# Product-network kernel: delta and linear matmuls moved from fp32 to split high/low float32r operands, with a new regrouping layout and step order

A Trainium2 kernel in raw Bass, reviewed for correctness before it was run.

## The reference

~~~python
import numpy as np
import jax
import jax.numpy as jnp
def _softmax(x, axis=-1):
    return jax.nn.softmax(x, axis=axis)
def _gelu(x):
    return jax.nn.gelu(x, approximate=True)
def _silu(x):
    return jax.nn.silu(x)
def _sigmoid(x):
    return jax.nn.sigmoid(x)
def _layernorm(x, axis=-1, eps=1e-05):
    m = jnp.mean(x, axis=axis, keepdims=True)
    v = jnp.var(x, axis=axis, keepdims=True)
    return (x - m) / jnp.sqrt(v + eps)
def _scatter_add(tgt, idx, src, axis=0):
    return tgt.at[idx].add(src)
def _segment_sum(src, seg, n):
    return jax.ops.segment_sum(src, seg, n)
kernel_name = 'mk_rec_standalone_d1_rec_r8_e2d238'
def setup_inputs(seed: int=0):
    np.random.seed(seed)
    _w = jnp.asarray
    def _rec_inputs():
        import jax
        import jax.numpy as jnp
        _rk = jax.random.key(seed)
        r_inputs = jnp.stack([jax.random.randint(jax.random.fold_in(jax.random.fold_in(_rk, 1), 0), (2048,), 0, 99999, jnp.int32), jax.random.randint(jax.random.fold_in(jax.random.fold_in(_rk, 1), 1), (2048,), 0, 12499, jnp.int32), jax.random.randint(jax.random.fold_in(jax.random.fold_in(_rk, 1), 2), (2048,), 4, 99997, jnp.int32), jax.random.randint(jax.random.fold_in(jax.random.fold_in(_rk, 1), 3), (2048,), 2, 99997, jnp.int32), jax.random.randint(jax.random.fold_in(jax.random.fold_in(_rk, 1), 4), (2048,), 1, 99988, jnp.int32), jax.random.randint(jax.random.fold_in(jax.random.fold_in(_rk, 1), 5), (2048,), 1, 99996, jnp.int32), jax.random.randint(jax.random.fold_in(jax.random.fold_in(_rk, 1), 6), (2048,), 12, 99997, jnp.int32), jax.random.randint(jax.random.fold_in(jax.random.fold_in(_rk, 1), 7), (2048,), 17, 99995, jnp.int32), jax.random.randint(jax.random.fold_in(jax.random.fold_in(_rk, 1), 8), (2048,), 0, 99998, jnp.int32), jax.random.randint(jax.random.fold_in(jax.random.fold_in(_rk, 1), 9), (2048,), 0, 99998, jnp.int32), jax.random.randint(jax.random.fold_in(jax.random.fold_in(_rk, 1), 10), (2048,), 3, 99993, jnp.int32), jax.random.randint(jax.random.fold_in(jax.random.fold_in(_rk, 1), 11), (2048,), 0, 99993, jnp.int32), jax.random.randint(jax.random.fold_in(jax.random.fold_in(_rk, 1), 12), (2048,), 1, 99988, jnp.int32), jax.random.randint(jax.random.fold_in(jax.random.fold_in(_rk, 1), 13), (2048,), 0, 99997, jnp.int32), jax.random.randint(jax.random.fold_in(jax.random.fold_in(_rk, 1), 14), (2048,), 3, 99993, jnp.int32), jax.random.randint(jax.random.fold_in(jax.random.fold_in(_rk, 1), 15), (2048,), 10, 99994, jnp.int32), jax.random.randint(jax.random.fold_in(jax.random.fold_in(_rk, 1), 16), (2048,), 10, 99998, jnp.int32), jax.random.randint(jax.random.fold_in(jax.random.fold_in(_rk, 1), 17), (2048,), 18, 99979, jnp.int32), jax.random.randint(jax.random.fold_in(jax.random.fold_in(_rk, 1), 18), (2048,), 1, 99996, jnp.int32), jax.random.randint(jax.random.fold_in(jax.random.fold_in(_rk, 1), 19), (2048,), 6, 99987, jnp.int32), jax.random.randint(jax.random.fold_in(jax.random.fold_in(_rk, 1), 20), (2048,), 6, 12500, jnp.int32), jax.random.randint(jax.random.fold_in(jax.random.fold_in(_rk, 1), 21), (2048,), 2, 12500, jnp.int32), jax.random.randint(jax.random.fold_in(jax.random.fold_in(_rk, 1), 22), (2048,), 7, 12498, jnp.int32), jax.random.randint(jax.random.fold_in(jax.random.fold_in(_rk, 1), 23), (2048,), 2, 99999, jnp.int32), jax.random.randint(jax.random.fold_in(jax.random.fold_in(_rk, 1), 24), (2048,), 29, 99990, jnp.int32), jax.random.randint(jax.random.fold_in(jax.random.fold_in(_rk, 1), 25), (2048,), 10, 99986, jnp.int32)], axis=1)
        return r_inputs
    r_inputs = _rec_inputs()
    def _L0_rec_setup():
        import jax, jax.numpy as jnp
        import numpy as np
        N_FEAT = 26
        VOCAB = 12500
        EMBED = 64
        OUT = 256
        BATCH = 2048
        key = jax.random.key(seed)
        ks = jax.random.split(key, 9)
        inputs = jax.random.randint(ks[0], (BATCH, N_FEAT), 0, VOCAB)
        tables = jax.random.normal(ks[1], (N_FEAT, VOCAB, EMBED), dtype=jnp.float32) * 0.05
        lin_w = jax.random.normal(ks[2], (N_FEAT * EMBED, OUT), dtype=jnp.float32) * 0.02
        lin_b = jnp.zeros((OUT,), dtype=jnp.float32)
        inner_w = jax.random.normal(ks[3], (OUT, N_FEAT), dtype=jnp.float32)
        w1 = jax.random.normal(ks[4], (OUT * 2, 32), dtype=jnp.float32) * 0.05
        b1 = jnp.zeros((32,), dtype=jnp.float32)
        w2 = jax.random.normal(ks[5], (32, 1), dtype=jnp.float32) * 0.1
        b2 = jnp.zeros((1,), dtype=jnp.float32)
        return {'inputs': inputs, 'tables': tables, 'lin_w': lin_w, 'lin_b': lin_b, 'inner_w': inner_w, 'w1': w1, 'b1': b1, 'w2': w2, 'b2': b2}
    _L0_rec_all = _L0_rec_setup()
    _L0_rec_in = {k: v for k, v in _L0_rec_all.items() if k in ('tables', 'lin_w', 'lin_b', 'inner_w', 'w1', 'b1', 'w2', 'b2')}
    del _L0_rec_all
    return {'r_inputs': r_inputs, 'L0_rec_tables': _L0_rec_in['tables'], 'L0_rec_lin_w': _L0_rec_in['lin_w'], 'L0_rec_lin_b': _L0_rec_in['lin_b'], 'L0_rec_inner_w': _L0_rec_in['inner_w'], 'L0_rec_w1': _L0_rec_in['w1'], 'L0_rec_b1': _L0_rec_in['b1'], 'L0_rec_w2': _L0_rec_in['w2'], 'L0_rec_b2': _L0_rec_in['b2']}
def reference(r_inputs, L0_rec_tables, L0_rec_lin_w, L0_rec_lin_b, L0_rec_inner_w, L0_rec_w1, L0_rec_b1, L0_rec_w2, L0_rec_b2):
    import jax
    import jax.numpy as jnp
    def _L0_rec_ref(inputs, tables, lin_w, lin_b, inner_w, w1, b1, w2, b2):
        import jax, jax.numpy as jnp
        import numpy as np
        N_FEAT = 26
        VOCAB = 12500
        EMBED = 64
        OUT = 256
        BATCH = 2048
        B = inputs.shape[0]
        emb = tables[jnp.arange(N_FEAT)[None, :], inputs]
        flat = emb.reshape(B, N_FEAT * EMBED)
        lz = flat @ lin_w + lin_b
        delta = jnp.einsum('bfe,of->boe', emb, inner_w)
        lp = jnp.sqrt(jnp.sum(delta * delta, axis=-1))
        prod_out = jnp.concatenate([lz, lp], axis=1)
        h = jax.nn.relu(prod_out @ w1 + b1)
        return jax.nn.sigmoid(h @ w2 + b2)
    y = _L0_rec_ref(r_inputs, L0_rec_tables, L0_rec_lin_w, L0_rec_lin_b, L0_rec_inner_w, L0_rec_w1, L0_rec_b1, L0_rec_w2, L0_rec_b2)
    return y
_drawn_inputs = setup_inputs
def setup_inputs(seed=0):
    import zlib
    import numpy as np
    out = dict(_drawn_inputs(seed))
    spreads = {'L0_rec_lin_b': (0.0, 2.0), 'L0_rec_b1': (0.0, 2.0)}
    factors = {'L0_rec_tables': 26.32, 'L0_rec_lin_w': 64.0, 'L0_rec_w1': 36.2, 'L0_rec_inner_w': 8.0}
    for name, (base, spread) in spreads.items():
        noise = np.random.default_rng([zlib.crc32(name.encode()), seed]).standard_normal(out[name].shape)
        drawn = base * np.exp(spread * noise) if base else spread * noise
        out[name] = jnp.asarray(drawn.astype(out[name].dtype))
    for name, factor in factors.items():
        out[name] = (out[name] * factor).astype(out[name].dtype)
    return out
~~~

## The kernel before

This version passed the check below.

~~~python
import concourse.bass as bass
from concourse import mybir
from contextlib import ExitStack
def product_network_kernel(
    nc: bass.Bass,
    r_inputs: bass.AP,
    tables: bass.AP,
    lin_w: bass.AP,
    lin_b: bass.AP,
    inner_w: bass.AP,
    w1: bass.AP,
    b1: bass.AP,
    w2: bass.AP,
    b2: bass.AP,
    out: bass.AP,
):
    fp32 = mybir.dt.float32
    i32 = mybir.dt.int32
    u32 = mybir.dt.uint32
    ALU = mybir.AluOpType
    ACT = mybir.ActivationFunctionType
    AX_X = mybir.AxisListType.X
    B, F = r_inputs.shape
    _, V, E = tables.shape
    O = inner_w.shape[0]
    HID = w1.shape[1]
    P = 128
    TILES = B // P
    RG = 32
    Q = P // RG
    R = F * Q
    EG = E // Q
    OH = O // P
    BANK = 512
    GRP = BANK // P
    GRPS = EG // GRP
    PAIRS = Q // 2
    STEPS = OH * GRPS * PAIRS
    STEP_COLS = 2 * BANK
    CHUNKS = 4
    CH_STEPS = STEPS // CHUNKS
    CH_COLS = CH_STEPS * STEP_COLS
    GATHER = 16 * F
    LIN_AT = STEPS // GRPS
    table_rows = tables.rearrange("f v e -> (f v) e")
    idx_dram = r_inputs.rearrange("(p t) f -> p (t f)", p=P)
    out_dram = out.rearrange("(p t) o -> p (t o)", p=P)
    lin_dram = lin_w.rearrange("(r g) o -> r g o", g=EG)
    ctx = ExitStack()
    with ctx:
        def sb(name, shape, dt=fp32):
            return ctx.enter_context(nc.sbuf_tensor(name, shape, dt))
        def sem(name):
            return ctx.enter_context(nc.semaphore(name))
        idx_raw = sb("idx_raw", [P, TILES * F], i32)
        idx_lim = sb("idx_lim", [P, TILES * F])
        idx_neg = sb("idx_neg", [P, TILES * F])
        idx_row = sb("idx_row", [P, TILES, F], u32)
        feat_row = sb("feat_row", [P, TILES * F], i32)
        idx_stage = sb("idx_stage", [P, 2, F], u32)
        emb = [sb(f"emb{s}", [P, F, E]) for s in range(2)]
        embT = [sb(f"embT{s}", [R, EG, P]) for s in range(2)]
        embG = [sb(f"embG{s}", [P, EG, P]) for s in range(2)]
        squares = sb("squares", [P, CHUNKS, CH_COLS])
        part_sum = sb("part_sum", [P, CHUNKS, P])
        sq_sum = sb("sq_sum", [P, OH, P])
        lp = sb("lp", [P, 2, OH, P])
        hid = sb("hid", [HID + 1, 2, P])
        y_all = sb("y_all", [P, TILES])
        y_sig = sb("y_sig", [P, TILES])
        ident = sb("ident", [P, P])
        inner_sb = sb("inner_sb", [P, OH, F])
        inner_rep = sb("inner_rep", [P, OH, Q, RG])
        innerT = sb("innerT", [P, OH, P])
        lin_sb = sb("lin_sb", [R, EG, O])
        linT = sb("linT", [P, 2, 2, OH, R])
        fold = sb("fold", [R, EG, HID])
        w1_sb = sb("w1_sb", [P, 2 * OH, HID])
        lin_b_sb = sb("lin_b_sb", [P, OH])
        b1_sb = sb("b1_sb", [HID, 1])
        hid_bias = sb("hid_bias", [HID, 1])
        w2_sb = sb("w2_sb", [HID + 1, 1])
        delta = [ctx.enter_context(nc.psum_tensor(f"delta{i}", [P, STEP_COLS], fp32)) for i in range(2)]
        turned = [ctx.enter_context(nc.psum_tensor(f"turned{i}", [P, BANK], fp32)) for i in range(2)]
        head = [ctx.enter_context(nc.psum_tensor(f"head{i}", [P, BANK], fp32)) for i in range(2)]
        pre_h = [head[s][0:HID, 0:P] for s in range(2)]
        y_ps = [head[s][:, P:P + 1] for s in range(2)]
        bias_ps = head[0][0:HID, 0:1]
        idx_loaded = sem("idx_loaded")
        inner_loaded = sem("inner_loaded")
        lin_loaded = sem("lin_loaded")
        small_loaded = sem("small_loaded")
        feat_ready = sem("feat_ready")
        ident_ready = sem("ident_ready")
        ident_zero = sem("ident_zero")
        idx_limited = sem("idx_limited")
        idx_based = sem("idx_based")
        rows_ready = sem("rows_ready")
        rep_zeroed = sem("rep_zeroed")
        rep_ready = sem("rep_ready")
        inner_turned = sem("inner_turned")
        innerT_ready = sem("innerT_ready")
        lin_turned = sem("lin_turned")
        linT_ready = sem("linT_ready")
        fold_done = sem("fold_done")
        fold_ready = sem("fold_ready")
        bias_done = sem("bias_done")
        bias_ready = sem("bias_ready")
        ones_ready = sem("ones_ready")
        staged = sem("staged")
        gather_begun = sem("gather_begun")
        gathered = [sem(f"gathered{s}") for s in range(2)]
        tile_turned = sem("tile_turned")
        embT_ready = sem("embT_ready")
        regrouped = [[sem(f"regrouped{s}_{m}") for m in range(2)] for s in range(2)]
        delta_done = sem("delta_done")
        squared = sem("squared")
        chunk_summed = sem("chunk_summed")
        half_summed = sem("half_summed")
        lp_ready = sem("lp_ready")
        linear_done = sem("linear_done")
        pre_h_done = sem("pre_h_done")
        hid_ready = sem("hid_ready")
        y_done = sem("y_done")
        y_kept = sem("y_kept")
        sig_ready = sem("sig_ready")
        out_stored = sem("out_stored")
        block = ctx.enter_context(nc.Block())
        @block.sync
        def _(sp):
            sp.dma_start(idx_raw[:, :], idx_dram).then_inc(idx_loaded, 16)
            sp.dma_start(inner_sb[:, :, :], inner_w.rearrange("(p h) f -> p h f", h=OH)).then_inc(inner_loaded, 16)
            sp.dma_start(w1_sb[:, :, :].rearrange("p (c h) n -> p c h n", h=OH),
                         w1.rearrange("(c p h) n -> p c h n", p=P, h=OH)).then_inc(small_loaded, 16)
            sp.dma_start(lin_b_sb[:, :], lin_b.rearrange("(p h) -> p h", h=OH)).then_inc(small_loaded, 16)
            sp.dma_start(b1_sb[:, :], b1.rearrange("(p o) -> p o", o=1)).then_inc(small_loaded, 16)
            sp.dma_start(w2_sb[0:HID, :], w2).then_inc(small_loaded, 16)
            sp.dma_start(w2_sb[HID:HID + 1, :], b2.rearrange("(p o) -> p o", o=1)).then_inc(small_loaded, 16)
            sp.dma_start(lin_sb[:, :, :], lin_dram).then_inc(lin_loaded, 16)
            def regroup_tile(j, s, first_use):
                t = j * 2 + s
                for m in range(2):
                    sp.wait_ge(embT_ready, t * GRPS + (m + 1) * GRPS // 2)
                    if m == 0 and not first_use:
                        sp.wait_ge(delta_done, t * STEPS - STEPS)
                    for q in range(Q):
                        half = slice(m * EG // 2, (m + 1) * EG // 2)
                        sp.dma_start(embG[s][q * RG:q * RG + F, half, :],
                                     embT[s][q::Q, half, :]).then_inc(regrouped[s][m], 16)
            regroup_tile(0, 0, True)
            regroup_tile(0, 1, True)
            with sp.Fori(1, TILES // 2) as j:
                regroup_tile(j, 0, False)
                regroup_tile(j, 1, False)
            sp.wait_ge(sig_ready, 1)
            sp.dma_start(out_dram, y_sig[:, :]).then_inc(out_stored, 16)
            sp.wait_ge(out_stored, 16)
        @block.gpsimd
        def _(pool):
            nc.gpsimd.iota(feat_row[:, :].rearrange("p (t f) -> p t f", f=F), [[0, TILES], [V, F]],
                           base=0, channel_multiplier=0).then_inc(feat_ready, 1)
            nc.gpsimd.memset(ident[:, :], 0.0).then_inc(ident_zero, 1)
            pool.wait_ge(ident_zero, 1)
            nc.gpsimd.affine_select(out=ident[:, :], in_=ident[:, :], compare_op=ALU.not_equal, fill=1.0,
                                    base=0, pattern=[[-1, P]], channel_multiplier=1).then_inc(ident_ready, 1)
            def gather_tile(j, s, first_use):
                pool.wait_ge(staged, j * 2 + (s + 1))
                if not first_use:
                    pool.wait_ge(tile_turned, (j * 2 + s - 1) * GRPS)
                pool.sem_inc(gather_begun, 1)
                for f in range(F):
                    nc.gpsimd.indirect_dma_start(
                        emb[s][:, f, :], None, table_rows,
                        bass.IndirectOffsetOnAxis(ap=idx_stage[:, s, f:f + 1], axis=0)).then_inc(gathered[s], 16)
            gather_tile(0, 0, True)
            gather_tile(0, 1, True)
            with pool.Fori(1, TILES // 2) as j:
                gather_tile(j, 0, False)
                gather_tile(j, 1, False)
        @block.tensor
        def _(pe):
            pe.wait_ge(ident_ready, 1)
            pe.wait_ge(rep_ready, 1)
            for h in range(OH):
                last = nc.tensor.transpose(turned[0][:, h * P:(h + 1) * P],
                                           inner_rep[:, h, :, :].rearrange("p q f -> p (q f)"), ident[:, :])
            last.then_inc(inner_turned, 1)
            pe.wait_ge(small_loaded, 16 * 5)
            for h in range(OH):
                last = nc.tensor.matmul(bias_ps, w1_sb[:, h, :], lin_b_sb[:, h:h + 1],
                                        start=(h == 0), stop=(h == OH - 1))
            last.then_inc(bias_done, 1)
            pe.wait_ge(lin_loaded, 16)
            def fold_products(i):
                pe.wait_ge(linT_ready, i + 1)
                for g in range(2):
                    for h in range(OH):
                        nc_last = nc.tensor.matmul(head[1][0:R, (2 * i + g) * HID:(2 * i + g + 1) * HID],
                                                   linT[:, i % 2, g, h, :], w1_sb[:, h, :],
                                                   start=(h == 0), stop=(h == OH - 1))
                nc_last.then_inc(fold_done, 1)
            for i in range(EG // 2):
                if i >= 2:
                    pe.wait_ge(linT_ready, i - 1)
                for g in range(2):
                    for h in range(OH):
                        c = (g * OH + h) * P
                        last = nc.tensor.transpose(delta[i % 2][:, c:c + R],
                                                   lin_sb[:, 2 * i + g, h::OH], ident[0:R, 0:R])
                last.then_inc(lin_turned, 1)
                if i >= 1:
                    fold_products(i - 1)
            fold_products(EG // 2 - 1)
            pe.wait_ge(fold_ready, 1)
            pe.wait_ge(bias_ready, 1)
            pe.wait_ge(innerT_ready, 1)
            def turn_tile(j, s):
                t = j * 2 + s
                pe.wait_ge(gathered[s], (j + 1) * GATHER)
                for k in range(GRPS):
                    if k >= 2:
                        pe.wait_ge(embT_ready, t * GRPS + (k - 1))
                    for g in range(GRP):
                        last = nc.tensor.transpose(
                            turned[k % 2][0:R, g * P:(g + 1) * P],
                            emb[s][:, :, :].rearrange("p f e -> p (f e)")[:, k * GRP + g::EG], ident[:, :])
                    last.then_inc(tile_turned, 1)
            def delta_step(j, s, step):
                t = j * 2 + s
                h, k, pair = step // (GRPS * PAIRS), step // PAIRS % GRPS, step % PAIRS
                if h == 0 and pair == 0 and k % (GRPS // 2) == 0:
                    m = k // (GRPS // 2)
                    pe.wait_ge(regrouped[s][m], (j + 1) * 16 * Q)
                if step >= 2:
                    pe.wait_ge(squared, t * STEPS + (step - 1))
                for i in range(2):
                    r = (pair * 2 + i) * RG
                    last = nc.tensor.matmul(delta[step % 2][:, i * BANK:(i + 1) * BANK],
                                            innerT[r:r + F, h, :],
                                            embG[s][r:r + F, k * GRP:(k + 1) * GRP, :].rearrange("p g b -> p (g b)"),
                                            start=True, stop=True)
                last.then_inc(delta_done, 1)
            def linear_part(s, k):
                for g in range(k * GRP, (k + 1) * GRP):
                    last = nc.tensor.matmul(pre_h[s], fold[:, g, :], embT[s][:, g, :],
                                            start=(g == 0), stop=False)
                return last
            def finish_lp(j, s):
                pe.wait_ge(lp_ready, j * 2 * OH + OH * (s + 1))
                for h in range(OH):
                    last = nc.tensor.matmul(pre_h[s], w1_sb[:, OH + h, :], lp[:, s, h, :],
                                            start=False, stop=(h == OH - 1))
                last.then_inc(pre_h_done, 1)
            def finish_y(j, s):
                pe.wait_ge(hid_ready, j * 2 + (s + 1))
                nc.tensor.matmul(y_ps[s], hid[:, s, :], w2_sb[:, :], start=True, stop=True).then_inc(y_done, 1)
            def tile(j, s, before):
                turn_tile(j, s)
                for step in range(STEPS):
                    delta_step(j, s, step)
                    if step % LIN_AT == LIN_AT - 1:
                        k = step // LIN_AT
                        last = linear_part(s, k)
                        if k == GRPS - 1:
                            last.then_inc(linear_done, 1)
                    if before is not None and step == 4:
                        finish_lp(*before)
                    if before is not None and step == 8:
                        finish_y(*before)
            tile(0, 0, None)
            tile(0, 1, (0, 0))
            with pe.Fori(1, TILES // 2) as j:
                tile(j, 0, (j - 1, 1))
                tile(j, 1, (j, 0))
            finish_lp(TILES // 2 - 1, 1)
            finish_y(TILES // 2 - 1, 1)
        @block.scalar
        def _(act):
            act.wait_ge(inner_turned, 1)
            nc.scalar.copy(innerT[:, :, :].rearrange("p h o -> p (h o)"),
                           turned[0][:, 0:OH * P]).then_inc(innerT_ready, 1)
            for i in range(EG // 2):
                act.wait_ge(lin_turned, i + 1)
                if i >= 2:
                    act.wait_ge(fold_done, i - 1)
                nc.scalar.copy(linT[:, i % 2, :, :, :].rearrange("p g h c -> p (g h) c"),
                               delta[i % 2][:, 0:2 * OH * P].rearrange("p (n c) -> p n c", c=P)[:, :, 0:R]).then_inc(linT_ready, 1)
            def keep_turned(j, s, k):
                t = j * 2 + s
                act.wait_ge(tile_turned, t * GRPS + (k + 1))
                nc.scalar.copy(embT[s][:, k * GRP:(k + 1) * GRP, :].rearrange("p g b -> p (g b)"),
                               turned[k % 2][0:R, :]).then_inc(embT_ready, 1)
            def square_step(j, s, step, first_tile):
                t = j * 2 + s
                chunk = step // CH_STEPS
                act.wait_ge(delta_done, t * STEPS + (step + 1))
                if not first_tile and step % CH_STEPS == 0:
                    act.wait_ge(chunk_summed, t * CHUNKS + (chunk + 1 - CHUNKS))
                c = step % CH_STEPS * STEP_COLS
                nc.scalar.activation(squares[:, chunk, c:c + STEP_COLS], delta[step % 2][:, :],
                                     ACT.Square).then_inc(squared, 1)
            def root(j, s, h):
                t = j * 2 + s
                act.wait_ge(half_summed, t * OH + (h + 1))
                nc.scalar.activation(lp[:, s, h, :], sq_sum[:, h, :], ACT.Sqrt).then_inc(lp_ready, 1)
            def tile(j, s, before, first_use):
                if not first_use:
                    act.wait_ge(linear_done, j * 2 + s - 1)
                for k in range(GRPS):
                    keep_turned(j, s, k)
                if before is not None:
                    root(*before, OH - 1)
                for step in range(STEPS):
                    square_step(j, s, step, before is None)
                    if step == 3 * STEPS // 4 - 1:
                        if not first_use:
                            act.wait_ge(pre_h_done, j * 2 + s - 1)
                        root(j, s, 0)
            tile(0, 0, None, True)
            tile(0, 1, (0, 0), True)
            with act.Fori(1, TILES // 2) as j:
                tile(j, 0, (j - 1, 1), False)
                tile(j, 1, (j, 0), False)
            root(TILES // 2 - 1, 1, OH - 1)
            act.wait_ge(y_kept, TILES)
            nc.scalar.activation(y_sig[:, :], y_all[:, :], ACT.Sigmoid).then_inc(sig_ready, 1)
        @block.vector
        def _(dve):
            dve.wait_ge(idx_loaded, 16)
            nc.vector.tensor_scalar(idx_lim[:, :], idx_raw[:, :], -V, V - 1, ALU.max, ALU.min).then_inc(idx_limited, 1)
            dve.wait_ge(idx_limited, 1)
            nc.vector.tensor_scalar(idx_neg[:, :], idx_lim[:, :], 0, V, ALU.is_lt, ALU.mult).then_inc(idx_based, 1)
            dve.wait_ge(idx_based, 1)
            nc.vector.tensor_tensor(idx_lim[:, :], idx_lim[:, :], idx_neg[:, :], ALU.add).then_inc(idx_based, 1)
            dve.wait_ge(idx_based, 2)
            dve.wait_ge(feat_ready, 1)
            nc.vector.tensor_tensor(idx_row[:, :, :].rearrange("p t f -> p (t f)"), idx_lim[:, :],
                                    feat_row[:, :], ALU.add).then_inc(rows_ready, 1)
            dve.wait_ge(rows_ready, 1)
            for s in range(2):
                nc.vector.tensor_copy(idx_stage[:, s, :], idx_row[:, s, :]).then_inc(staged, 1)
            nc.vector.memset(inner_rep[:, :, :, :], 0.0).then_inc(rep_zeroed, 1)
            nc.vector.memset(hid[HID:HID + 1, :, :], 1.0).then_inc(ones_ready, 1)
            dve.wait_ge(rep_zeroed, 1)
            dve.wait_ge(inner_loaded, 16)
            for q in range(Q):
                last = nc.vector.tensor_copy(inner_rep[:, :, q, 0:F], inner_sb[:, :, :])
            last.then_inc(rep_ready, 1)
            dve.wait_ge(bias_done, 1)
            nc.vector.tensor_tensor(hid_bias[:, :], bias_ps, b1_sb[:, :], ALU.add).then_inc(bias_ready, 1)
            dve.wait_ge(fold_done, EG // 2)
            nc.vector.tensor_copy(fold[:, :, :].rearrange("p g n -> p (g n)"), head[1][0:R, 0:EG * HID]).then_inc(fold_ready, 1)
            dve.wait_ge(bias_ready, 1)
            def sum_chunk(j, s, chunk, first_tile):
                t = j * 2 + s
                dve.wait_ge(squared, t * STEPS + CH_STEPS * (chunk + 1))
                nc.vector.tensor_reduce(part_sum[:, chunk, :], squares[:, chunk, :].rearrange("p (e b) -> p b e", b=P),
                                        AX_X, ALU.add).then_inc(chunk_summed, 1)
                if chunk % 2 == 1:
                    h = chunk // 2
                    dve.wait_ge(chunk_summed, t * CHUNKS + (chunk + 1))
                    if not first_tile:
                        dve.wait_ge(lp_ready, t * OH + (h + 1 - OH))
                    nc.vector.tensor_tensor(sq_sum[:, h, :], part_sum[:, chunk - 1, :], part_sum[:, chunk, :],
                                            ALU.add).then_inc(half_summed, 1)
            def relu(j, s):
                t = j * 2 + s
                dve.wait_ge(pre_h_done, t + 1)
                nc.vector.tensor_scalar(hid[0:HID, s, :], pre_h[s], hid_bias[:, :], 0.0,
                                        ALU.add, ALU.max).then_inc(hid_ready, 1)
            def keep_y(j, s):
                t = j * 2 + s
                dve.wait_ge(y_done, t + 1)
                nc.vector.tensor_copy(y_all[:, bass.ds(t, 1)], y_ps[s]).then_inc(y_kept, 1)
            def tile(j, s, before, stage_next):
                if stage_next:
                    dve.wait_ge(gathered[s], (j + 1) * GATHER)
                    nc.vector.tensor_copy(idx_stage[:, s, :],
                                          idx_row[:, bass.ds(j * 2 + (s + 2), 1), :].rearrange("p t f -> p (t f)")
                                          ).then_inc(staged, 1)
                for chunk in range(CHUNKS):
                    sum_chunk(j, s, chunk, before is None)
                    if chunk == 1 and before is not None:
                        relu(*before)
                    if chunk == 2 and before is not None:
                        keep_y(*before)
            tile(0, 0, None, True)
            tile(0, 1, (0, 0), True)
            with dve.Fori(1, TILES // 2 - 1) as j:
                tile(j, 0, (j - 1, 1), True)
                tile(j, 1, (j, 0), True)
            last_pair = TILES // 2 - 1
            tile(last_pair, 0, (last_pair - 1, 1), False)
            tile(last_pair, 1, (last_pair, 0), False)
            relu(last_pair, 1)
            keep_y(last_pair, 1)
_INS = ['r_inputs', 'L0_rec_tables', 'L0_rec_lin_w', 'L0_rec_lin_b', 'L0_rec_inner_w',
        'L0_rec_w1', 'L0_rec_b1', 'L0_rec_w2', 'L0_rec_b2']
_OUTS = [((2048, 1), 'float32')]
def kernel(**inputs):
    import numpy as _np
    import concourse.bacc as _bacc
    from concourse import mybir as _mybir
    from concourse.bass_utils import run_bass_kernel_spmd as _run
    nc = _bacc.Bacc("TRN2", target_bir_lowering=False, num_devices=1)
    arrays, args = {}, []
    for name in _INS:
        a = _np.ascontiguousarray(inputs[name])
        arrays[f"in_{name}_dram"] = a
        args.append(nc.dram_tensor(f"in_{name}_dram", a.shape, _mybir.dt.from_np(a.dtype), kind="ExternalInput").ap())
    for i, (shape, dtype) in enumerate(_OUTS):
        dt = _mybir.dt.from_np(_np.dtype(dtype))
        args.append(nc.dram_tensor(f"out_{i}_dram", shape, dt, kind="ExternalOutput").ap())
    product_network_kernel(nc, *args)
    r = _run(nc, [arrays], core_ids=[0])
    return r.results[0]["out_0_dram"]
~~~

## The change

The change replaces slow fp32 matmuls in the main loop with float32r ones while keeping close to fp32 accuracy. Each operand is split into a rounded high part and a rounded remainder, and all four cross products are summed. For delta, the four products are stacked along the contraction axis (4 parts of 26 features, K = 104). For the linear term, they are four accumulating matmuls per group. The steps are reordered by embedding half and output half, and `lin_sb` borrows space in `squares` to make room for the larger `emb_parts`.

~~~diff
--- before.py
+++ after.py
@@ -14,8 +14,9 @@
     b2: bass.AP,
     out: bass.AP,
 ):
     fp32 = mybir.dt.float32
+    fp32r = mybir.dt.float32r
     i32 = mybir.dt.int32
     u32 = mybir.dt.uint32
     ALU = mybir.AluOpType
     ACT = mybir.ActivationFunctionType
@@ -25,24 +26,25 @@
     O = inner_w.shape[0]
     HID = w1.shape[1]
     P = 128
     TILES = B // P
-    RG = 32
-    Q = P // RG
+    Q = 4
+    EG = E // Q
     R = F * Q
-    EG = E // Q
+    PARTS = 4
+    K = PARTS * F
     OH = O // P
     BANK = 512
     GRP = BANK // P
     GRPS = EG // GRP
-    PAIRS = Q // 2
-    STEPS = OH * GRPS * PAIRS
     STEP_COLS = 2 * BANK
+    STEP_E = 2 * GRP
     CHUNKS = 4
-    CH_STEPS = STEPS // CHUNKS
+    CH_STEPS = E // 2 // STEP_E
+    STEPS = CHUNKS * CH_STEPS
     CH_COLS = CH_STEPS * STEP_COLS
     GATHER = 16 * F
-    LIN_AT = STEPS // GRPS
+    REGROUP = 16 * 2 * PARTS
     table_rows = tables.rearrange("f v e -> (f v) e")
     idx_dram = r_inputs.rearrange("(p t) f -> p (t f)", p=P)
     out_dram = out.rearrange("(p t) o -> p (t o)", p=P)
     lin_dram = lin_w.rearrange("(r g) o -> r g o", g=EG)
@@ -58,10 +60,11 @@
         idx_row = sb("idx_row", [P, TILES, F], u32)
         feat_row = sb("feat_row", [P, TILES * F], i32)
         idx_stage = sb("idx_stage", [P, 2, F], u32)
         emb = [sb(f"emb{s}", [P, F, E]) for s in range(2)]
-        embT = [sb(f"embT{s}", [R, EG, P]) for s in range(2)]
-        embG = [sb(f"embG{s}", [P, EG, P]) for s in range(2)]
+        emb_hi = [sb(f"emb_hi{s}", [R, EG, P], fp32r) for s in range(2)]
+        emb_lo = [sb(f"emb_lo{s}", [R, EG, P], fp32r) for s in range(2)]
+        emb_parts = [sb(f"emb_parts{s}", [K, E, P], fp32r) for s in range(2)]
         squares = sb("squares", [P, CHUNKS, CH_COLS])
         part_sum = sb("part_sum", [P, CHUNKS, P])
         sq_sum = sb("sq_sum", [P, OH, P])
         lp = sb("lp", [P, 2, OH, P])
@@ -69,13 +72,14 @@
         y_all = sb("y_all", [P, TILES])
         y_sig = sb("y_sig", [P, TILES])
         ident = sb("ident", [P, P])
         inner_sb = sb("inner_sb", [P, OH, F])
-        inner_rep = sb("inner_rep", [P, OH, Q, RG])
-        innerT = sb("innerT", [P, OH, P])
-        lin_sb = sb("lin_sb", [R, EG, O])
+        inner_parts = sb("inner_parts", [P, OH, PARTS, F])
+        innerT = sb("innerT", [K, OH, P], fp32r)
+        lin_sb = squares[0:R, 0, :].rearrange("r (g o) -> r g o", o=O)
         linT = sb("linT", [P, 2, 2, OH, R])
-        fold = sb("fold", [R, EG, HID])
+        fold_hi = sb("fold_hi", [R, EG, HID], fp32r)
+        fold_lo = sb("fold_lo", [R, EG, HID], fp32r)
         w1_sb = sb("w1_sb", [P, 2 * OH, HID])
         lin_b_sb = sb("lin_b_sb", [P, OH])
         b1_sb = sb("b1_sb", [HID, 1])
         hid_bias = sb("hid_bias", [HID, 1])
@@ -95,24 +99,26 @@
         ident_zero = sem("ident_zero")
         idx_limited = sem("idx_limited")
         idx_based = sem("idx_based")
         rows_ready = sem("rows_ready")
-        rep_zeroed = sem("rep_zeroed")
-        rep_ready = sem("rep_ready")
+        inner_high = sem("inner_high")
+        inner_split = sem("inner_split")
         inner_turned = sem("inner_turned")
         innerT_ready = sem("innerT_ready")
         lin_turned = sem("lin_turned")
         linT_ready = sem("linT_ready")
         fold_done = sem("fold_done")
+        fold_high = sem("fold_high")
         fold_ready = sem("fold_ready")
         bias_done = sem("bias_done")
         bias_ready = sem("bias_ready")
         ones_ready = sem("ones_ready")
         staged = sem("staged")
         gather_begun = sem("gather_begun")
         gathered = [sem(f"gathered{s}") for s in range(2)]
         tile_turned = sem("tile_turned")
-        embT_ready = sem("embT_ready")
+        high_ready = sem("high_ready")
+        low_ready = sem("low_ready")
         regrouped = [[sem(f"regrouped{s}_{m}") for m in range(2)] for s in range(2)]
         delta_done = sem("delta_done")
         squared = sem("squared")
         chunk_summed = sem("chunk_summed")
@@ -138,16 +144,17 @@
             sp.dma_start(w2_sb[HID:HID + 1, :], b2.rearrange("(p o) -> p o", o=1)).then_inc(small_loaded, 16)
             sp.dma_start(lin_sb[:, :, :], lin_dram).then_inc(lin_loaded, 16)
             def regroup_tile(j, s, first_use):
                 t = j * 2 + s
-                for m in range(2):
-                    sp.wait_ge(embT_ready, t * GRPS + (m + 1) * GRPS // 2)
-                    if m == 0 and not first_use:
-                        sp.wait_ge(delta_done, t * STEPS - STEPS)
-                    for q in range(Q):
-                        half = slice(m * EG // 2, (m + 1) * EG // 2)
-                        sp.dma_start(embG[s][q * RG:q * RG + F, half, :],
-                                     embT[s][q::Q, half, :]).then_inc(regrouped[s][m], 16)
+                sp.wait_ge(high_ready, (t + 1) * GRPS)
+                sp.wait_ge(low_ready, (t + 1) * GRPS)
+                if not first_use:
+                    sp.wait_ge(delta_done, (t - 1) * STEPS)
+                for q in range(Q):
+                    for part in range(PARTS):
+                        src = (emb_hi, emb_lo)[part % 2][s]
+                        sp.dma_start(emb_parts[s][part * F:(part + 1) * F, q * EG:(q + 1) * EG, :],
+                                     src[q::Q, :, :]).then_inc(regrouped[s][q // 2], 16)
             regroup_tile(0, 0, True)
             regroup_tile(0, 1, True)
             with sp.Fori(1, TILES // 2) as j:
                 regroup_tile(j, 0, False)
@@ -179,12 +186,12 @@
                 gather_tile(j, 1, False)
         @block.tensor
         def _(pe):
             pe.wait_ge(ident_ready, 1)
-            pe.wait_ge(rep_ready, 1)
+            pe.wait_ge(inner_split, 1)
             for h in range(OH):
-                last = nc.tensor.transpose(turned[0][:, h * P:(h + 1) * P],
-                                           inner_rep[:, h, :, :].rearrange("p q f -> p (q f)"), ident[:, :])
+                last = nc.tensor.transpose(turned[0][0:K, h * P:(h + 1) * P],
+                                           inner_parts[:, h, :, :].rearrange("p c f -> p (c f)"), ident[:, :])
             last.then_inc(inner_turned, 1)
             pe.wait_ge(small_loaded, 16 * 5)
             for h in range(OH):
                 last = nc.tensor.matmul(bias_ps, w1_sb[:, h, :], lin_b_sb[:, h:h + 1],
@@ -218,33 +225,33 @@
                 t = j * 2 + s
                 pe.wait_ge(gathered[s], (j + 1) * GATHER)
                 for k in range(GRPS):
                     if k >= 2:
-                        pe.wait_ge(embT_ready, t * GRPS + (k - 1))
+                        pe.wait_ge(low_ready, t * GRPS + (k - 1))
                     for g in range(GRP):
                         last = nc.tensor.transpose(
                             turned[k % 2][0:R, g * P:(g + 1) * P],
                             emb[s][:, :, :].rearrange("p f e -> p (f e)")[:, k * GRP + g::EG], ident[:, :])
                     last.then_inc(tile_turned, 1)
             def delta_step(j, s, step):
                 t = j * 2 + s
-                h, k, pair = step // (GRPS * PAIRS), step // PAIRS % GRPS, step % PAIRS
-                if h == 0 and pair == 0 and k % (GRPS // 2) == 0:
-                    m = k // (GRPS // 2)
-                    pe.wait_ge(regrouped[s][m], (j + 1) * 16 * Q)
+                chunk, e0 = step // CH_STEPS, step % CH_STEPS * STEP_E
+                m, h = chunk // OH, chunk % OH
+                if step % (OH * CH_STEPS) == 0:
+                    pe.wait_ge(regrouped[s][m], (j + 1) * REGROUP)
                 if step >= 2:
                     pe.wait_ge(squared, t * STEPS + (step - 1))
                 for i in range(2):
-                    r = (pair * 2 + i) * RG
-                    last = nc.tensor.matmul(delta[step % 2][:, i * BANK:(i + 1) * BANK],
-                                            innerT[r:r + F, h, :],
-                                            embG[s][r:r + F, k * GRP:(k + 1) * GRP, :].rearrange("p g b -> p (g b)"),
+                    e = m * E // 2 + e0 + i * GRP
+                    last = nc.tensor.matmul(delta[step % 2][:, i * BANK:(i + 1) * BANK], innerT[:, h, :],
+                                            emb_parts[s][:, e:e + GRP, :].rearrange("k e b -> k (e b)"),
                                             start=True, stop=True)
                 last.then_inc(delta_done, 1)
-            def linear_part(s, k):
-                for g in range(k * GRP, (k + 1) * GRP):
-                    last = nc.tensor.matmul(pre_h[s], fold[:, g, :], embT[s][:, g, :],
-                                            start=(g == 0), stop=False)
+            def linear_part(s, g):
+                for part, (w, x) in enumerate(((fold_lo, emb_lo), (fold_lo, emb_hi), (fold_hi, emb_lo),
+                                               (fold_hi, emb_hi))):
+                    last = nc.tensor.matmul(pre_h[s], w[:, g, :], x[s][:, g, :],
+                                            start=(g == 0 and part == 0), stop=False)
                 return last
             def finish_lp(j, s):
                 pe.wait_ge(lp_ready, j * 2 * OH + OH * (s + 1))
                 for h in range(OH):
@@ -257,13 +264,11 @@
             def tile(j, s, before):
                 turn_tile(j, s)
                 for step in range(STEPS):
                     delta_step(j, s, step)
-                    if step % LIN_AT == LIN_AT - 1:
-                        k = step // LIN_AT
-                        last = linear_part(s, k)
-                        if k == GRPS - 1:
-                            last.then_inc(linear_done, 1)
+                    last = linear_part(s, step)
+                    if step == STEPS - 1:
+                        last.then_inc(linear_done, 1)
                     if before is not None and step == 4:
                         finish_lp(*before)
                     if before is not None and step == 8:
                         finish_y(*before)
@@ -276,10 +281,10 @@
             finish_y(TILES // 2 - 1, 1)
         @block.scalar
         def _(act):
             act.wait_ge(inner_turned, 1)
-            nc.scalar.copy(innerT[:, :, :].rearrange("p h o -> p (h o)"),
-                           turned[0][:, 0:OH * P]).then_inc(innerT_ready, 1)
+            nc.scalar.copy(innerT[:, :, :].rearrange("k h o -> k (h o)"),
+                           turned[0][0:K, 0:OH * P]).then_inc(innerT_ready, 1)
             for i in range(EG // 2):
                 act.wait_ge(lin_turned, i + 1)
                 if i >= 2:
                     act.wait_ge(fold_done, i - 1)
@@ -287,10 +292,10 @@
                                delta[i % 2][:, 0:2 * OH * P].rearrange("p (n c) -> p n c", c=P)[:, :, 0:R]).then_inc(linT_ready, 1)
             def keep_turned(j, s, k):
                 t = j * 2 + s
                 act.wait_ge(tile_turned, t * GRPS + (k + 1))
-                nc.scalar.copy(embT[s][:, k * GRP:(k + 1) * GRP, :].rearrange("p g b -> p (g b)"),
-                               turned[k % 2][0:R, :]).then_inc(embT_ready, 1)
+                nc.scalar.copy(emb_hi[s][:, k * GRP:(k + 1) * GRP, :].rearrange("r g b -> r (g b)"),
+                               turned[k % 2][0:R, :]).then_inc(high_ready, 1)
             def square_step(j, s, step, first_tile):
                 t = j * 2 + s
                 chunk = step // CH_STEPS
                 act.wait_ge(delta_done, t * STEPS + (step + 1))
@@ -311,9 +316,9 @@
                 if before is not None:
                     root(*before, OH - 1)
                 for step in range(STEPS):
                     square_step(j, s, step, before is None)
-                    if step == 3 * STEPS // 4 - 1:
+                    if step == STEPS - 2:
                         if not first_use:
                             act.wait_ge(pre_h_done, j * 2 + s - 1)
                         root(j, s, 0)
             tile(0, 0, None, True)
@@ -338,31 +343,39 @@
                                     feat_row[:, :], ALU.add).then_inc(rows_ready, 1)
             dve.wait_ge(rows_ready, 1)
             for s in range(2):
                 nc.vector.tensor_copy(idx_stage[:, s, :], idx_row[:, s, :]).then_inc(staged, 1)
-            nc.vector.memset(inner_rep[:, :, :, :], 0.0).then_inc(rep_zeroed, 1)
             nc.vector.memset(hid[HID:HID + 1, :, :], 1.0).then_inc(ones_ready, 1)
-            dve.wait_ge(rep_zeroed, 1)
             dve.wait_ge(inner_loaded, 16)
-            for q in range(Q):
-                last = nc.vector.tensor_copy(inner_rep[:, :, q, 0:F], inner_sb[:, :, :])
-            last.then_inc(rep_ready, 1)
+            for part in range(2):
+                last = nc.vector.tensor_copy(inner_parts[:, :, part, :].bitcast(fp32r), inner_sb[:, :, :])
+            last.then_inc(inner_high, 1)
+            dve.wait_ge(inner_high, 1)
+            for part in range(2, PARTS):
+                last = nc.vector.tensor_tensor(inner_parts[:, :, part, :], inner_sb[:, :, :], inner_parts[:, :, 0, :],
+                                               ALU.subtract)
+            last.then_inc(inner_split, 1)
             dve.wait_ge(bias_done, 1)
             nc.vector.tensor_tensor(hid_bias[:, :], bias_ps, b1_sb[:, :], ALU.add).then_inc(bias_ready, 1)
             dve.wait_ge(fold_done, EG // 2)
-            nc.vector.tensor_copy(fold[:, :, :].rearrange("p g n -> p (g n)"), head[1][0:R, 0:EG * HID]).then_inc(fold_ready, 1)
+            nc.vector.tensor_copy(fold_hi[:, :, :].rearrange("r g n -> r (g n)"),
+                                  head[1][0:R, 0:EG * HID]).then_inc(fold_high, 1)
+            dve.wait_ge(fold_high, 1)
+            nc.vector.tensor_tensor(fold_lo[:, :, :].rearrange("r g n -> r (g n)"), head[1][0:R, 0:EG * HID],
+                                    fold_hi[:, :, :].bitcast(fp32).rearrange("r g n -> r (g n)"),
+                                    ALU.subtract).then_inc(fold_ready, 1)
             dve.wait_ge(bias_ready, 1)
             def sum_chunk(j, s, chunk, first_tile):
                 t = j * 2 + s
                 dve.wait_ge(squared, t * STEPS + CH_STEPS * (chunk + 1))
                 nc.vector.tensor_reduce(part_sum[:, chunk, :], squares[:, chunk, :].rearrange("p (e b) -> p b e", b=P),
                                         AX_X, ALU.add).then_inc(chunk_summed, 1)
-                if chunk % 2 == 1:
-                    h = chunk // 2
+                if chunk >= OH:
+                    h = chunk - OH
                     dve.wait_ge(chunk_summed, t * CHUNKS + (chunk + 1))
                     if not first_tile:
                         dve.wait_ge(lp_ready, t * OH + (h + 1 - OH))
-                    nc.vector.tensor_tensor(sq_sum[:, h, :], part_sum[:, chunk - 1, :], part_sum[:, chunk, :],
+                    nc.vector.tensor_tensor(sq_sum[:, h, :], part_sum[:, h, :], part_sum[:, chunk, :],
                                             ALU.add).then_inc(half_summed, 1)
             def relu(j, s):
                 t = j * 2 + s
                 dve.wait_ge(pre_h_done, t + 1)
@@ -371,9 +384,18 @@
             def keep_y(j, s):
                 t = j * 2 + s
                 dve.wait_ge(y_done, t + 1)
                 nc.vector.tensor_copy(y_all[:, bass.ds(t, 1)], y_ps[s]).then_inc(y_kept, 1)
+            def split_turned(j, s, k):
+                t = j * 2 + s
+                dve.wait_ge(high_ready, t * GRPS + (k + 1))
+                cols = slice(k * GRP, (k + 1) * GRP)
+                nc.vector.tensor_tensor(emb_lo[s][:, cols, :].rearrange("r g b -> r (g b)"), turned[k % 2][0:R, :],
+                                        emb_hi[s][:, cols, :].bitcast(fp32).rearrange("r g b -> r (g b)"),
+                                        ALU.subtract).then_inc(low_ready, 1)
             def tile(j, s, before, stage_next):
+                for k in range(GRPS):
+                    split_turned(j, s, k)
                 if stage_next:
                     dve.wait_ge(gathered[s], (j + 1) * GATHER)
                     nc.vector.tensor_copy(idx_stage[:, s, :],
                                           idx_row[:, bass.ds(j * 2 + (s + 2), 1), :].rearrange("p t f -> p (t f)")
~~~

## The check

The check is the build for the chip, then a run in the instruction-level simulator with its race detector on. The run must end, and the outputs must be finite and agree with the reference within bounds. The ways it can end:

A. it passes
B. a data race: two accesses to the same memory (SBUF, PSUM or DRAM) that nothing orders, a PSUM bank conflict among them
C. a semaphore race: a wait that different increments can meet, or an increment or clear that is not ordered with a wait and can change what the wait sees
D. deadlock or hang: instructions wait on each other for ever, whether the build finds the cycle, the simulator stops, or the run times out
E. NaN or inf turns up in an output or on the way
F. wrong values: finite, but they differ from the reference by more than the check allows
G. a read of memory that was never written or still holds another tile's data, or an access out of bounds
H. the build refuses the kernel: no space, an operand or instruction that the hardware rules do not allow, or a check of the builder such as low-precision accumulation
I. the chip stops the program with an error

## The review, before the run

**Least trusted: dtypes of the regroup DMAs.** `emb_hi`, `emb_lo` and `emb_parts` are all declared `fp32r`. `regroup_tile` copies between them on the sync engine: `sp.dma_start(emb_parts[s][part * F:(part + 1) * F, q * EG:(q + 1) * EG, :], src[q::Q, :, :])`. No bitcast stands on either side.

The Trainium skill (DMA: Bandwidth & Descriptors) says that a float32r source is read as float32, so any DMA into a float32r destination counts as a cast. It also says casting DMAs belong to the GpSimd software path alone, and that this is enforced at build time. Here the source becomes float32, the destination stays float32r, and the issuer is SP. Equal declared dtypes do not help. Nothing in the code closes this suspicion. The old copy was fp32 to fp32 and never met the rule. Viewing both sides as fp32 would avoid the cast, but a check that matmul inputs were rounded by their producer might then need satisfying. Issuing from `nc.gpsimd` is the other way out.

**SBUF space.** The large items per partition are:
- `emb_parts` 65,536 and `squares` 65,536
- `emb_hi` plus `emb_lo` 32,768
- `emb` 13,312 and the index arrays about 8,500

With the rest the total is about 202,600 bytes, against about 212,992 usable. It fits, and only because `lin_sb` is aliased.

**`lin_sb` inside `squares`.** The DMA write is ordered by `pe.wait_ge(lin_loaded, 16)`. ACT waits `lin_turned` up to 8 before its first square, so every transpose has finished reading. Safe.

**Semaphore counts.**
- Each `regrouped[s][m]` gets 2 q × 4 parts × 16 = 128 per tile, which equals `REGROUP`. The waits fall at steps 0 and 8.
- `high_ready` and `low_ready` gain 4 per tile, and SP waits for `(t + 1) * GRPS`.
- `STEPS` stays 16 and `CH_STEPS` stays 4, so the `squared` and `chunk_summed` formulas hold.

**`turned` banks.** DVE reads after `high_ready`, hence after the ACT copy. PE rewrites only after `low_ready` reaches `t * GRPS + (k - 1)`. Across tiles, the `regrouped` wait carries the previous tile's `low_ready`. No bank overlap.

**Reuse of `emb_hi` and `emb_lo`.** ACT waits `linear_done` for tile t-2, and DVE follows ACT through `high_ready`. PE has already waited for both regroup halves of t-2, so those DMAs have finished reading. `emb_parts` reuse is held by `sp.wait_ge(delta_done, (t - 1) * STEPS)`.

**`head` banks.** `linear_part` now begins at step 0. The preceding `regrouped` wait depends on this tile's `split_turned`, which follows `keep_y` of t-2 on DVE. The `fold_hi` and `fold_lo` reads finish before PE passes `fold_ready`.

**Deadlock.** `root(j, s, 0)` after step 14 needs chunk 2, meaning 12 squares, which are done. That chunk follows `relu(before)`, which needs `finish_lp` at PE step 4. `finish_lp` needs the previous tile's second root, which ACT runs before its squares. `finish_y` at step 8 needs only chunks 0 and 1. There is no cycle.

**Layout.** Row r = 4f + q, so `src[q::Q]` yields the features for e = 16q + g. Inner parts are hi, hi, lo, lo; embedding parts are hi, lo, hi, lo. All four products appear. Chunks 0 and 2 belong to h = 0, chunks 1 and 3 to h = 1, matching `part_sum[:, h, :]` plus `part_sum[:, chunk, :]`.

**Other operands.** Both operands of each converted matmul are float32r. The `innerT`, `fold` and embedding splits are written by compute engines into float32r views. Each DVE subtract takes at most one PSUM input. Contraction over 104 partitions starts at partition 0. No unwritten region is read.

**Numerics.** The remainders are taken from the stored rounded high parts, so the split is consistent.

Chances: A 13%, B 2%, C 1%, D 1%, E 1%, F 3%, G 1%, H 77%, I 1%.

Forecast: H.

## The result

The version was refused by the build.

~~~text
ValueError: only gpsimd can initiate dmas that cast (dtypes that differ, or float32r to float32r), but attempted to cast in_=AP(tensor=SBTensorHandle(name='emb_hi0', shape=VecI64([104, 16, 128]), dtype=dt.float32r, base_partition=0, manual_sbuf_range=None, manual_base_name=None, donated_from=None), offset=0, ap=[[8192, 26], [128, 16], [1, 128]], const_val=None, runtime_checks=(), dep_tracking_offset=None) to out=AP(tensor=SBTensorHandle(name='emb_parts0', shape=VecI64([104, 64, 128]), dtype=dt.float32r, base_partition=0, manual_sbuf_range=None, manual_base_name=None, donated_from=None), offset=0, ap=[[8192, 26], [128, 16], [1, 128]], const_val=None, runtime_checks=(), dep_tracking_offset=None)
  line 436, in kernel: product_network_kernel(nc, *args)
  line 135, in product_network_kernel: @block.sync
  line 157, in _: regroup_tile(0, 0, True)
  line 155, in regroup_tile: sp.dma_start(emb_parts[s][part * F:(part + 1) * F, q * EG:(q + 1) * EG, :],
~~~

## The repair

A later version passed the same check. Against the failing version:

~~~diff
--- before.py
+++ after.py
@@ -152,8 +152,8 @@
                 for q in range(Q):
                     for part in range(PARTS):
                         src = (emb_hi, emb_lo)[part % 2][s]
-                        sp.dma_start(emb_parts[s][part * F:(part + 1) * F, q * EG:(q + 1) * EG, :],
-                                     src[q::Q, :, :]).then_inc(regrouped[s][q // 2], 16)
+                        sp.dma_start(emb_parts[s][part * F:(part + 1) * F, q * EG:(q + 1) * EG, :].bitcast(fp32),
+                                     src[q::Q, :, :].bitcast(fp32)).then_inc(regrouped[s][q // 2], 16)
             regroup_tile(0, 0, True)
             regroup_tile(0, 1, True)
             with sp.Fori(1, TILES // 2) as j:
~~~

## Why

**The fault.** The change gives the regrouping buffers a new dtype. `emb_hi`, `emb_lo` and `emb_parts` are all declared with `fp32r`, which is `mybir.dt.float32r`. `regroup_tile` then copies between them with a DMA issued by the sync engine:

`sp.dma_start(emb_parts[s][part * F:(part + 1) * F, q * EG:(q + 1) * EG, :],`
`src[q::Q, :, :]).then_inc(regrouped[s][q // 2], 16)`

Source and destination carry the same dtype, so the line looks like a plain copy. The builder does not treat it as one. The Trainium skill (DMA: Bandwidth & Descriptors) says that a DMA reads a float32r source as float32, so a float32r destination always makes the transfer a cast. Casting belongs to DMAs issued from GpSimd. The tool message states the same rule: "only gpsimd can initiate dmas that cast (dtypes that differ, or float32r to float32r)".

**How the message arises.** The builder traces the sync block first. The loads ahead of the regrouping, including the one into `lin_sb` (a view of the fp32 `squares`), have no float32r destination and go through. The next DMA is in `regroup_tile(0, 0, True)`.

There q = 0 and part = 0, so `src` is `emb_hi[0]`. The message confirms this with `emb_hi0`, `emb_parts0` and offset 0 on both sides. The patterns agree as well. The source steps Q = 4 rows of 16 × 128 elements, which is 8192. The destination steps one row of 64 × 128 elements, also 8192. The layout is as intended, and only the dtype is refused.

The version before the change never met the rule, because `embT` and `embG` took the default `dt=fp32`.

**The repair.** It changes one statement and adds `.bitcast(fp32)` to both sides. The builder now sees float32 copied to float32, which is no cast, so SP may issue it.

This cures the fault and does not merely hide it. The copy was only meant to move bytes. `emb_hi` is already written as float32r by the ACT copy in `keep_turned`, and `emb_lo` by the DVE subtract in `split_turned`. A second conversion has nothing to add. The matmuls still read `emb_parts` under its declared float32r dtype.

The repair has no unrelated lines. The semaphores, the step order, the `lin_sb` alias, the SBUF budget and the high/low splits are untouched. The repaired version passed the same check, so none of them holds a fault that this check catches.

**Not settled.** The refusal came while the sync block was being traced, so the failing run says nothing about the blocks after it; only the repaired run does. Whether a bitcast on the destination alone would do is not run. By the skill's wording the source would be read as float32 anyway, but the message also lists "dtypes that differ". Issuing the copies from `nc.gpsimd` without bitcasts is also not run.

## On a chip

The build refuses the kernel, so this version never reaches a chip. The skill's DMA page gives casting to the GpSimd path alone and says the split is enforced at build time. Nothing shown tells what a sync-engine DMA would do to these already rounded bytes if the check were absent.

## The review in hindsight

The review was right, in both letter and place. The deciding step was to set the declared dtypes of `emb_hi`, `emb_lo` and `emb_parts` beside the engine that issues the copy, and then to refuse the comfort of matching types: "Equal declared dtypes do not help." That is the "float32r to float32r" clause of the tool message.

It also named the cure that was later used, viewing both sides as fp32. It added a doubt that a check on rounded matmul inputs "might then need satisfying". The repaired version passed with both sides bitcast, so no such check stood in the way. The parts it closed as safe (space, counts, reuse, deadlock, layout, numerics) are borne out as far as this check sees, since the repaired version leaves them unchanged and passes.

## What to carry to other kernels

When buffers are retyped to float32r for faster matmuls, revisit every DMA that writes them and not only the matmuls. A DMA from float32r to float32r counts as a cast although the dtypes match, and only GpSimd may issue casting DMAs. If the bytes were already rounded by the engine that wrote them, view both sides of the copy as float32; that form passed here from the sync engine.
